# A change to a kernel

A Trainium2 kernel in raw Bass. Each change is traced through the code before it is run; then its result is given, and at the end why.

## The inputs

From the reference program:

~~~python
kernel_name = 'mk_seq_preln_d2_jaxref_r4_5b9f25'
~~~

The reference program's inputs, by name, type and shape:

~~~text
L0_attn_x: float32 [2, 2048, 256]
L0_attn_norm_w: float32 [256]
L0_attn_norm_b: float32 [256]
L0_attn_W_in: float32 [256, 1024]
L0_attn_conv_w: float32 [512, 1, 4]
L0_attn_conv_b: float32 [512]
L0_attn_W_x: float32 [512, 96]
L0_attn_W_dt: float32 [64, 512]
L0_attn_b_dt: float32 [512]
L0_attn_A_log: float32 [512, 16]
L0_attn_D: float32 [512]
L0_attn_W_out: float32 [512, 256]
L0_ffn_sim_matrix: float32 [256, 16]
L0_ffn_gates: float32 [16]
L0_ffn_q_proj: float32 [16, 256, 64]
L0_ffn_k_proj: float32 [16, 256, 64]
L0_ffn_v_proj: float32 [16, 256, 64]
L0_ffn_o_proj: float32 [16, 64, 256]
L1_attn_Wq: float32 [256, 256]
L1_attn_bq: float32 [256]
L1_attn_Wk: float32 [64, 256]
L1_attn_bk: float32 [64]
L1_attn_Wv: float32 [64, 256]
L1_attn_bv: float32 [64]
L1_attn_Wo: float32 [256, 256]
L1_attn_bo: float32 [256]
L1_ffn_q_proj_w: float32 [128, 256]
L1_ffn_router_w: float32 [48, 128]
L1_ffn_aux_keys: float32 [1024, 128]
L1_ffn_aux_values: float32 [1024, 256]
L1_ffn_reliability_mask: float32 [1024]
L1_ffn_unc_w1: float32 [64, 256]
L1_ffn_unc_b1: float32 [64]
L1_ffn_unc_w2: float32 [1, 64]
L1_ffn_unc_b2: float32 [1]
L1_ffn_gate_w1: float32 []
L1_ffn_gate_bias: float32 []
~~~

## The kernel

This version passes the check below. Parts that the changes do not touch are left out, as marked.

~~~python
import numpy as np
import concourse.bass as bass
from concourse import mybir
from contextlib import ExitStack
FP32 = mybir.dt.float32
BF16 = mybir.dt.bfloat16
ALU = mybir.AluOpType
ACT = mybir.ActivationFunctionType
AXIS_X = mybir.AxisListType.X
ds = bass.ds
B, L, D = 2, 2048, 256
T = B * L
TILE = 128
NT = T // TILE
CH = 512
TPC = CH // TILE
NCH = T // CH
CPB = L // CH
KD = D // 128
DI, DTR, NS, KC = 512, 64, 16, 4
NDI = DI // 128
EPS = 1e-5
class Chain:
    def __init__(self, eng, sem, base=0):
        self.eng, self.sem, self.base, self.n = eng, sem, base, 0
    def mark(self, ins):
        ins.then_inc(self.sem, 1)
        self.n += 1
    def wait(self):
        self.eng.wait_ge(self.sem, self.base + self.n)
    def step(self, ins):
        self.mark(ins)
        self.wait()
# ... lines 34 to 37 left out
    def sb(self, name, shape, dt=FP32):
        return self.enter_context(self.nc.sbuf_tensor(f"{self.name}_{name}", shape, dt))
    def ps(self, name, shape, dt=FP32):
        return self.enter_context(self.nc.psum_tensor(f"{self.name}_{name}", shape, dt))
    def sem(self, name):
        self.sems.append(self.nc.alloc_semaphore(f"{self.name}_{name}"))
        return self.sems[-1]
# ... lines 45 to 48 left out
def chunk_layernorm(nc, ch, xin, xout, st, pow_in, pow_out, var_ready, rstd_ready, nth):
    for j in range(TPC):
        ch.mark(nc.vector.bn_stats(st[:, j, 0:6], xin[:, j, :]))
    ch.wait()
    me, mo, ve, vo = (st[:, :, k] for k in (1, 4, 2, 5))
    mean, diff = st[:, :, 6], st[:, :, 7]
    ch.mark(nc.vector.tensor_tensor(mean, me, mo, ALU.add))
    ch.mark(nc.vector.tensor_tensor(diff, me, mo, ALU.subtract))
    ch.step(nc.vector.tensor_tensor(pow_in[:, 0:TPC], ve, vo, ALU.add))
    ch.mark(nc.vector.tensor_scalar(mean, mean, 0.5, None, ALU.mult))
    ch.mark(nc.vector.tensor_tensor(diff, diff, diff, ALU.mult))
    ch.step(nc.vector.tensor_scalar(pow_in[:, 0:TPC], pow_in[:, 0:TPC], 1.0 / D, EPS, ALU.mult, ALU.add))
    nc.vector.scalar_tensor_tensor(pow_in[:, 0:TPC], diff, 0.25, pow_in[:, 0:TPC], ALU.mult, ALU.add).then_inc(var_ready, 1)
    ch.eng.wait_ge(rstd_ready, nth)
    for j in range(TPC):
        ch.mark(nc.vector.tensor_scalar(xout[:, j, :], xin[:, j, :], st[:, j, 6:7], pow_out[:, j:j + 1], ALU.subtract, ALU.mult))
CHUNK_LN_MARKS = TPC + 6 + TPC
def at_least(eng, sem, value):
    if not isinstance(value, int) or value > 0:
        eng.wait_ge(sem, value)
def mamba_front(nc, a):
    with Scope(nc, "front") as s:
        x, xr, xn = (s.sb(n, [128, 2, TPC, D]) for n in ("x", "xr", "xn"))
        st = s.sb("st", [128, 2, TPC, 6])
        mean, var, rstd, both, shift, grow = (s.sb(n, [128, 2, TPC]) for n in ("mean", "var", "rstd", "both", "shift", "grow"))
        sq, diff, mhalf = (s.sb(n, [128, TPC]) for n in ("sq", "diff", "mhalf"))
        ident = s.sb("ident", [128, 128])
        w_in = s.sb("w_in", [128, KD, 2 * DI])
# ... lines 77 to 86 left out
        pT = s.ps("pT", [128, KD, CH])
# ... lines 88 to 90 left out
        w_loaded, in_loaded, xr_out, u_out, g_out, d_out, bc_out = (s.sem(n) for n in (
            "w_loaded", "in_loaded", "xr_out", "u_out", "g_out", "d_out", "bc_out"))
# ... lines 93 to 96 left out
        dbl_psum, dbl_ready, dt_psum, dt_relu, dt_read, exp_ready, log_ready, d_ready = (s.sem(n) for n in (
            "dbl_psum", "dbl_ready", "dt_psum", "dt_relu", "dt_read", "exp_ready", "log_ready", "d_ready"))
        x_view = a["x"].rearrange("(n p) d -> p n d", p=128)
        xr_view = a["xr"].rearrange("(n p) d -> p n d", p=128)
        uT_view, gT_view, dT_view = (a[n].rearrange("(m p) t -> p m t", p=128) for n in ("uT", "gT", "dT"))
        WLOADS = 7
        with nc.Block() as block:
# ... lines 104 to 199 left out
                def statistics(c):
                    dve.wait_ge(x_in[c % 2], (c // 2 + 1) * 16)
                    at_least(dve, scale_ready, c - 1)
                    for j in range(TPC):
                        nc.vector.bn_stats(st[:, c % 2, j, :], x[:, c % 2, j, :]).then_inc(stats_ready, 1)
                def normalize(c):
                    dve.wait_ge(scale_ready, c + 1)
                    at_least(dve, xnT_psum, c - 1)
                    for j in range(TPC):
                        ins = nc.vector.tensor_scalar(xn[:, c % 2, j, :], x[:, c % 2, j, :], mean[:, c % 2, j:j + 1], both[:, c % 2, j:j + 1], ALU.subtract, ALU.mult)
                    ins.then_inc(xn_ready, 1)
# ... lines 211 to 255 left out
                def move_in(c):
                    act.wait_ge(xnT_psum, c + 1)
                    at_least(act, z_psum, (c - 1) * NDI)
                    for k in range(KD):
                        nc.scalar.activation(xnT[:, c % 2, k, :], pT[:, k, :], ACT.Identity, bias=norm_b[:, k:k + 1], scale=norm_w[:, k:k + 1]).then_inc(xnT_ready, 1)
# ... lines 261 to 316 left out
            def _(pe):
# ... lines 318 to 345 left out
                for c in range(NCH):
# ... lines 347 to 350 left out
                    for m in range(NDI):
                        pe.wait_ge(u_ready, c * NDI + m + 1)
                        ins = nc.tensor.matmul(pDBL[0:DTR + 2 * NS, :], w_x[:, m, :], uT[:, m, :], start=(m == 0), stop=(m == NDI - 1))
# ... lines 354 to 364 left out
def selective_scan(nc, a):
# ... lines 366 to 369 left out
    BQ = NS // 4
# ... lines 371 to 374 left out
    with Scope(nc, "scan") as s:
        ident = s.sb("ident", [128, 128])
# ... lines 377 to 389 left out
        unit_in, g_in, y_out = ([s.sem(f"{n}_{par}") for par in ("even", "odd")] for n in ("unit_in", "g_in", "y_out"))
        b_in = [[s.sem(f"b_in_{par}{i}") for i in range(4)] for par in ("even", "odd")]
# ... lines 392 to 394 left out
        dT_view, uT_view, gT_view, yT_view = (a[n].rearrange("(m p) t -> p m t", p=128) for n in ("dT", "uT", "gT", "yT"))
        BC = a["BC"]
        with nc.Block() as block:
            @block.sync
            def _(sp):
# ... lines 400 to 406 left out
                def load_b(u, i):
                    src = BC[i * BQ:(i + 1) * BQ, u * CH:(u + 1) * CH]
# ... lines 409 to 438 left out
            def _(pool):
# ... lines 440 to 444 left out
                for u in range(UNITS):
                    for n in range(NS):
                        pool.wait_ge(du_ready, u + 1)
                        pool.wait_ge(b_in[u % 2][n // BQ], (u // 2 + 1) * 16)
                        G = u * NS + n
# ... lines 450 to 455 left out
            def _(act):
# ... lines 457 to 467 left out
                for k in range(LAST * NDI):
# ... lines 469 to 474 left out
                    if k == 1:
# ... lines 476 to 478 left out
                        nc.scalar.activation(c_t[:].rearrange("p t n -> p (t n)"), hT[:, 1, :], ACT.Copy).then_inc(c_ready, 1)
# ... lines 480 to 485 left out
            def _(dve):
# ... lines 487 to 491 left out
                def keep_state(G):
                    dve.wait_ge(scan_done, (G + 1) * NDI)
                    nc.vector.reduce_max(states[:, G % NS, :], h[:, G % NH, :, CH - 1:CH], AXIS_X).then_inc(state_kept, 1)
# ... lines 495 to 512 left out
            def _(pe):
# ... lines 514 to 520 left out
                def add(i):
# ... lines 522 to 526 left out
                    for m in range(NDI):
                        last = nc.tensor.matmul(y_acc[:, m, tile * 128:(tile + 1) * 128], hcT[:, i % NHC, m * 128:(m + 1) * 128], ident[:],
# ... lines 529 to 536 left out
                for t in range(NT):
                    last = nc.tensor.transpose(hT[:, 1, t * NS:(t + 1) * NS], c_rows[:, t * 128:(t + 1) * 128], ident[0:NS, 0:NS])
                last.then_inc(c_psum, 1)
                added = 0
                for i in range(LAST * TPC):
                    G, tile = divmod(i, TPC)
                    u, n = divmod(G, G_UNIT)
# ... lines 544 to 546 left out
                    ready = u * I_UNIT if u and i % I_UNIT < HOLD else i - 1
                    for _ in range(2):
                        if added < ready:
                            add(added)
                            added += 1
                    if tile == TPC - 1 and n in D_AT:
                        skip(u, D_AT.index(n))
                for i in range(added, LAST * TPC):
                    add(i)
        s.clear()
NE, HD = 16, 64
QKV = 3 * HD
def expert_front(nc, a):
    with Scope(nc, "moe") as s:
        w_out = s.sb("w_out", [128, NDI, D])
        w_qkv = s.sb("w_qkv", [128, KD, NE * QKV])
        sim, sim_sq = s.sb("sim", [128, KD, NE]), s.sb("sim_sq", [128, KD, NE])
        sim_inv, sim_eps = s.sb("sim_inv", [128, NE]), s.sb("sim_eps", [128, NE])
        gate_sig = s.sb("gate_sig", [128, NE])
        expert_no = s.sb("expert_no", [128, NE])
        ident, ones, mhalf = s.sb("ident", [128, 128]), s.sb("ones", [128, 128]), s.sb("mhalf", [128, NE])
        yT, xr = s.sb("yT", [128, NDI, CH]), s.sb("xr", [128, TPC, D])
# ... lines 569 to 681 stand in the diff
                    ch.mark(nc.vector.tensor_scalar(gated[:], logit[:], 0.0, None, ALU.max))
# ... lines 683 to 695 stand in the diff
                        ch.mark(nc.vector.tensor_scalar(fall[:, j, :], expert_no[:], top_f[:, j, 0:1], idle[:, j:j + 1], ALU.is_equal, ALU.mult))
                    for j in range(TPC):
                        ch.mark(nc.vector.tensor_scalar(fall2[:, j, :], expert_no[:], top_f[:, j, 1:2], idle[:, j:j + 1], ALU.is_equal, ALU.mult))
                    ch.wait()
                    ch.step(nc.vector.tensor_tensor(active[:], active[:], fall[:], ALU.add))
                    ch.step(nc.vector.tensor_tensor(active[:], active[:], fall2[:], ALU.add))
                    dve.wait_ge(exp_ready, c + 1)
# ... lines 703 to 804 stand in the diff
                    last.then_inc(xT_psum, 1)
                def logits(c):
                    pe.wait_ge(xT_ready, (c + 1) * KD)
# ... lines 808 to 861 stand in the diff
    GRP = CH // TILE
    SCALE = float(HD) ** -0.5
    KO = NE * HD // 128
    with Scope(nc, "causal") as s:
        ident, above = s.sb("ident", [128, 128]), s.sb("above", [128, 128])
        w_o = s.sb("w_o", [128, KO, D])
        qT, kT = s.sb("qT", [HD, L]), s.sb("kT", [HD, L])
        v, rw, x = s.sb("v", [128, QT, HD]), s.sb("rw", [128, QT, NE]), s.sb("x", [128, QT, D])
        probs = s.sb("probs", [128, 2, L])
        probsT = s.sb("probsT", [128, 2, CH])
        smax, nmax, ssum, rsum = (s.sb(n, [128, QT]) for n in ("smax", "nmax", "ssum", "rsum"))
        attn, mixed = s.sb("attn", [128, 2, HD]), s.sb("mixed", [128, 2, NE, HD])
        mixedT = s.sb("mixedT", [128, KO, TILE])
        pS = s.ps("pS", [128, L])
        pT = s.ps("pT", [128, 2, CH])
        pA, pO = s.ps("pA", [128, CH]), s.ps("pO", [128, CH])
        w_in, qk_in, v_in, rw_in, x_in, x_out = (s.sem(n) for n in ("w_in", "qk_in", "v_in", "rw_in", "x_in", "x_out"))
        (s_psum, masked, max_ready, nmax_ready, exp_done, mT_psum, mT_moved, pT_psum, pT_moved, attn_psum, rsum_ready, attn_ready,
         mix_ready, o_psum, x_ready) = (s.sem(n) for n in (
             "s_psum", "masked", "max_ready", "nmax_ready", "exp_done", "mT_psum", "mT_moved", "pT_psum", "pT_moved", "attn_psum", "rsum_ready",
             "attn_ready", "mix_ready", "o_psum", "x_ready"))
        rw_view, v_view, x1_view, x2_view = (a[n].rearrange("(n p) d -> p n d", p=128) for n in ("rw", "v0", "x1", "x2"))
# ... lines 884 to 893 left out
        assert len(uses) % 2 == 0
        def bank(kind, n):
            return uses.index((kind, n)) % 2
        with nc.Block() as block:
            @block.sync
            def _(sp):
                def load_qk(b):
                    sp.dma_start(qT[:], a["qkT"][0:HD, ds(b * L, L)]).then_inc(qk_in, 16)
                    sp.dma_start(kT[:], a["qkT"][HD:2 * HD, ds(b * L, L)]).then_inc(qk_in, 16)
                def load_v(b):
                    sp.dma_start(v[:], v_view[:, ds(b * QT, QT), :]).then_inc(v_in, 16)
                def load_rw(b):
                    sp.dma_start(rw[:], rw_view[:, ds(b * QT, QT), :]).then_inc(rw_in, 16)
                def load_x(b):
                    sp.dma_start(x[:], x1_view[:, ds(b * QT, QT), :]).then_inc(x_in, 16)
                def store_x(b):
                    n = QT // QUARTERS
                    for i in range(QUARTERS):
                        sp.wait_ge(x_ready, b * QT + (i + 1) * n)
                        sp.dma_start(x2_view[:, ds(b * QT + i * n, n), :], x[:, i * n:(i + 1) * n, :]).then_inc(x_out, 16)
                load_qk(0)
                sp.dma_start(above[:], a["above"]).then_inc(w_in, 16)
                sp.dma_start(ident[:], a["ident"]).then_inc(w_in, 16)
                load_v(0)
                load_rw(0)
                sp.dma_start(w_o[:], a["w_o"].rearrange("(m p) n -> p m n", p=128)).then_inc(w_in, 16)
                load_x(0)
                with sp.Fori(0, B - 1) as b:
# ... lines 922 to 925 left out
                    sp.wait_ge(mix_ready, (b + 1) * QT)
# ... lines 927 to 933 left out
            def _(dve):
                with dve.Fori(0, B) as b:
                    def peak(qt):
# ... lines 937 to 940 left out
                        nc.vector.reduce_max(smax[:, qt:qt + 1], pS[:, 0:(qt + 1) * 128], AXIS_X).then_inc(max_ready, 1)
# ... lines 942 to 979 left out
            def _(act):
# ... lines 981 to 998 left out
            def _(pe):
                with pe.Fori(0, B) as b:
# ... lines 1001 to 1007 left out
                    def bank_free(kind, n):
                        at = uses.index((kind, n)) - 2
                        if at < 0:
                            pe.wait_ge(mT_moved, b * 2 * QT)
                        elif uses[at][0] == "m":
                            pe.wait_ge(mT_moved, b * 2 * QT + uses[at][1] + 1)
                        else:
                            pe.wait_ge(pT_moved, b * PER_B + uses[at][1] + 1)
                    def mixed_transposes(t):
                        pe.wait_ge(mix_ready, b * QT + t + 1)
                        src = mixed[:, t % 2, :, :].rearrange("p e d -> p (e d)")
# ... lines 1019 to 1024 left out
                    def outputs(t, m0, m1):
                        for m in range(m0, m1):
# ... lines 1027 to 1030 left out
                            ins = nc.tensor.matmul(pO[:, 0:D], mixedT[:, m, :], w_o[:, m, :], start=(m == 0), stop=(m == KO - 1))
# ... lines 1032 to 1071 left out
NH, NKV, HW = 16, 4, 16
KVD = NKV * HW
def rotary_front(nc, a):
    with Scope(nc, "rot") as s:
# ... lines 1076 to 1078 left out
        ident, mhalf = s.sb("ident", [128, 128]), s.sb("mhalf", [128, TPC])
# ... lines 1080 to 1083 left out
        x, xh = s.sb("x", [128, 2, TPC, D]), s.sb("xh", [128, TPC, D])
        st, var, rstd = s.sb("st", [128, TPC, 8]), s.sb("var", [128, TPC]), s.sb("rstd", [128, TPC])
        xT = s.sb("xT", [128, 2, KD, CH])
# ... lines 1087 to 1089 left out
        pP = s.ps("pP", [128, 4, CH])
        pT = s.ps("pT", [128, KD, CH])
        pV = s.ps("pV", [128, CH])
        w_in = s.sem("w_in")
# ... lines 1094 to 1096 left out
             "dve_sem", "half_set", "var_ready", "rstd_ready", "xh_ready", "xT_psum", "xT_ready", "p_psum", "straight_ready",
             "crossed_ready", "q_ready", "part0", "part1", "rest_ready", "part2", "v_psum", "v_ready", "parts_out", "v_out"))
        x_view, v_view = (a[n].rearrange("(n p) d -> p n d", p=128) for n in ("x2", "v1"))
        W = D + KVD
        NW = 9
# ... lines 1102 to 1135 left out
                def root(c):
                    pool.wait_ge(var_ready, c + 1)
                    nc.gpsimd.tensor_tensor(rstd[:], var[:], mhalf[:], ALU.pow).then_inc(rstd_ready, 1)
# ... lines 1139 to 1185 left out
                def move_in(c, par):
                    act.wait_ge(xT_psum, c + 1)
                    at_least(act, v_psum, c - 1)
                    for k in range(KD):
                        nc.scalar.activation(xT[:, par, k, :], pT[:, k, :], ACT.Copy).then_inc(xT_ready, 1)
# ... lines 1191 to 1234 left out
def full_attention(nc, a):
    G = NH // NKV
# ... lines 1237 to 1273 left out
        ident, ident_bf = s.sb("ident", [128, 128]), s.sb("ident_bf", [128, 128], BF16)
# ... lines 1275 to 1292 left out
        kmax_in, kexp_in, v_in = ([s.sem(f"{n}_{par}") for par in ("even", "odd")] for n in ("kmax_in", "kexp_in", "v_in"))
# ... lines 1294 to 1296 left out
        peak_ready, parts_ready, split_sem, inv_ready, ctx_ready = (s.sem(n) for n in ("peak_ready", "parts_ready", "split_sem", "inv_ready", "ctx_ready"))
        v_view = a["v1"].rearrange("(n p) d -> p n d", p=128)
# ... lines 1299 to 1466 left out
                def bank_free(item, u, start, end):
                    p = UNIT.index(item) - EB
                    prior, v = (UNIT[p], u) if p >= 0 else (UNIT[p + P_UNIT], u - 1)
                    if (start and p < 0) or gone(prior, start and p >= 0, end and p >= 0):
                        return
                    if prior[0] == "e":
                        at_least(pe, exp_done, v * E_UNIT + prior[1] + 1)
                    elif prior[0] == "row":
                        at_least(pe, row_moved, of_unit(prior, v) * G + prior[1] + 1)
                    else:
                        at_least(pe, out_moved, v)
# ... lines 1478 to 1559 left out
BOT, RD, NK, TOP, UH = 128, 48, 1024, 8, 64
def key_lookup(nc, a):
    KV = NK // 128
    GONE = -3.0e38
    with Scope(nc, "look") as s:
        ident, ones, mhalf = s.sb("ident", [128, 128]), s.sb("ones", [128, 128]), s.sb("mhalf", [128, TPC])
# ... lines 1566 to 1572 left out
        ctxT, xT = s.sb("ctxT", [128, KD, CH]), s.sb("xT", [128, KD, CH])
        x3, xh = s.sb("x3", [128, TPC, D]), s.sb("xh", [128, TPC, D])
        st, var, rstd, st_h = s.sb("st", [128, TPC, 8]), s.sb("var", [128, TPC]), s.sb("rstd", [128, TPC]), s.sb("st_h", [128, TPC, 6])
        query, h1 = s.sb("query", [BOT, CH]), s.sb("h1", [UH, CH])
        top, ntop = s.sb("top", [128, 2, TOP]), s.sb("ntop", [128, 2])
        left, expd, weight = s.sb("left", [128, 2, NK]), s.sb("expd", [128, 2, NK]), s.sb("weight", [128, 2, NK])
# ... lines 1579 to 1582 left out
        mean_v, var_v, tmp_v, logv, gate = (s.sb(n, [128, NT]) for n in ("mean_v", "var_v", "tmp_v", "logv", "gate"))
# ... lines 1584 to 1586 left out
        pT = s.ps("pT", [128, 2, CH])
        pL, pX = s.ps("pL", [128, CH]), s.ps("pX", [128, CH])
        w_in = s.sem("w_in")
        c_in = s.sem("c_in")
        dve_sem, const_set, biased, var_ready, rstd_ready = (s.sem(n) for n in ("dve_sem", "const_set", "biased", "var_ready", "rstd_ready"))
        ctx_psum, xh_psum, wt_psum, ctx_moved, xh_moved, wt_moved = (s.sem(n) for n in ("ctx_psum", "xh_psum", "wt_psum", "ctx_moved", "xh_moved", "wt_moved"))
        x3_psum, query_psum, rq_psum, h1_psum, learn_psum = (s.sem(n) for n in ("x3_psum", "query_psum", "rq_psum", "h1_psum", "learn_psum"))
        x3_ready, xh_ready, query_ready, rq_ready, h1_ready = (s.sem(n) for n in ("x3_ready", "xh_ready", "query_ready", "rq_ready", "h1_ready"))
        s_psum, ntop_ready, left_ready, exp_ready, weight_ready, look_psum, look_ready = (s.sem(n) for n in (
            "s_psum", "ntop_ready", "left_ready", "exp_ready", "weight_ready", "look_psum", "look_ready"))
# ... lines 1597 to 1602 left out
        NW = 16
        HIGH = 64
        with nc.Block() as block:
# ... lines 1606 to 1640 left out
            KEEP_MARKS = TPC + 2
            TILE_MARKS = 2
# ... lines 1643 to 1650 left out
                def normalize(c, base):
                    ch = Chain(dve, dve_sem, base)
                    dve.wait_ge(x3_ready, (c + 1) * TPC)
                    at_least(dve, xh_psum, c)
                    chunk_layernorm(nc, ch, x3, xh, st, var, rstd, var_ready, rstd_ready, c + 1)
                    ch.wait()
                    dve.sem_inc(xh_ready, 1)
                    assert ch.n == CHUNK_LN_MARKS
# ... lines 1659 to 1993 left out
    a['expert_no'] = np.tile(np.arange(16, dtype=np.float32), (128, 1))
# ... lines 1995 to 2031 left out
~~~

## The check

Each version is built for the chip and then run in the instruction-level simulator with its race detector on. The run must end, and the outputs must be finite and agree with the reference within bounds. A version can fail by a data race, a semaphore race, a deadlock, NaN or inf, wrong values, a read of memory that it has not written, or a refusal by the build. The simulator fills memory that was never written with NaN and refuses most reads of bytes that still belong to an earlier tile. The race detector takes semaphore waits and drains, with what follows from them, as order. Queue order serves between TensorE's matmuls and transposes, except in the row-tile case below; on another engine it does not order a compute instruction's write after an earlier compute instruction's read, whatever the distance. It also counts as data races, when nothing orders them, two engines on one PSUM bank and 32-partition quadrant, reads included; two matmuls from different row tiles of one tiling mode into one bank and quadrant; and two Pool instructions in which different Q7 cores both read or both write the same 16 partitions, the cores being counted from each operand's start partition. A wait on an engine's compute instruction covers its earlier compute instructions. Most reads of SBUF or PSUM bytes last written under another tensor's name are refused, padding included.

## Change 1, to the kernel above

~~~diff
--- before.py
+++ after.py
@@ -569,113 +569,139 @@
         x1, xh, sq = s.sb("x1", [128, TPC, D]), s.sb("xh", [128, TPC, D]), s.sb("sq", [128, D])
         st, var, rstd = s.sb("st", [128, TPC, 8]), s.sb("var", [128, TPC]), s.sb("rstd", [128, TPC])
         ssq, ssq_clamped, inv_norm = s.sb("ssq", [128, TPC]), s.sb("ssq_clamped", [128, TPC]), s.sb("inv_norm", [128, TPC])
-        xT = s.sb("xT", [128, KD, CH])
-        logit, gated, active, shifted, expd, rw = (s.sb(n, [128, TPC, NE]) for n in ("logit", "gated", "active", "shifted", "expd", "rw"))
+        xT = s.sb("xT", [128, 2, KD, CH])
+        rw = s.sb("rw", [128, 2, TPC, NE])
+        logit, gated, active, shifted, expd = (s.sb(n, [128, TPC, NE]) for n in ("logit", "gated", "active", "shifted", "expd"))
         top, top_idx, top_f = s.sb("top", [128, TPC, 8]), s.sb("top_idx", [128, TPC, 8], mybir.dt.uint32), s.sb("top_f", [128, TPC, 8])
         fall, fall2 = s.sb("fall", [128, TPC, NE]), s.sb("fall2", [128, TPC, NE])
         gmax, idle, total = s.sb("gmax", [128, TPC]), s.sb("idle", [128, TPC]), s.sb("total", [128, TPC])
         acc = s.sb("acc", [128, TPC, 2, QKV])
-        mixed = s.sb("mixed", [128, TPC, QKV])
+        mixed = s.sb("mixed", [128, 2, TPC, QKV])
         qkT = s.sb("qkT", [128, CH])
         NP = 4
         pP = s.ps("pP", [128, NP, CH])
         pT = s.ps("pT", [128, KD, CH])
         pX = s.ps("pX", [128, CH])
         pQK = s.ps("pQK", [128, CH])
-        w_loaded, y_in, x1_out, rw_out, qk_out, v_out = (s.sem(n) for n in ("w_loaded", "y_in", "x1_out", "rw_out", "qk_out", "v_out"))
-        dve_sem, const_set, sim_ready, ssq_ready = (s.sem(n) for n in ("dve_sem", "const_set", "sim_ready", "ssq_ready"))
-        x1_psum, x1_ready, var_ready, rstd_ready, xh_ready, norm_ready, inv_ready = (s.sem(n) for n in (
-            "x1_psum", "x1_ready", "var_ready", "rstd_ready", "xh_ready", "norm_ready", "inv_ready"))
-        xT_psum, xT_ready, lg_psum, lg_read, shift_ready, exp_ready, rw_ready = (s.sem(n) for n in (
-            "xT_psum", "xT_ready", "lg_psum", "lg_read", "shift_ready", "exp_ready", "rw_ready"))
-        p_psum, p_read, mix_ready, qk_psum, qk_ready, sim_psum, simsq_ready, sig_ready, pow_sim, pow_sim_in = (s.sem(n) for n in (
-            "p_psum", "p_read", "mix_ready", "qk_psum", "qk_ready", "sim_psum", "simsq_ready", "sig_ready", "pow_sim", "pow_sim_in"))
+        sim_in, y_in, w_in, ident_in, aux_in, qkv_in = (s.sem(n) for n in ("sim_in", "y_in", "w_in", "ident_in", "aux_in", "qkv_in"))
+        x1_out, rw_out, qk_out, v_out = (s.sem(n) for n in ("x1_out", "rw_out", "qk_out", "v_out"))
+        const_set, simsq_ready, sim_psum, eps_ready, pow_sim, sim_ready, sig_ready = (s.sem(n) for n in (
+            "const_set", "simsq_ready", "sim_psum", "eps_ready", "pow_sim", "sim_ready", "sig_ready"))
+        x1_psum, x1_ready, ln_step, var_ready, rstd_ready, xh_ready, norm_ready, ssq_ready, inv_ready = (s.sem(n) for n in (
+            "x1_psum", "x1_ready", "ln_step", "var_ready", "rstd_ready", "xh_ready", "norm_ready", "ssq_ready", "inv_ready"))
+        xT_psum, xT_ready, lg_psum, lg_read, gate_step, shift_ready, exp_ready, rw_ready = (s.sem(n) for n in (
+            "xT_psum", "xT_ready", "lg_psum", "lg_read", "gate_step", "shift_ready", "exp_ready", "rw_ready"))
+        p_psum, acc_step, mix_ready, qk_psum, qk_ready = (s.sem(n) for n in ("p_psum", "acc_step", "mix_ready", "qk_psum", "qk_ready"))
         yT_view = a["yT"].rearrange("(m p) t -> p m t", p=128)
         xr_view, x1_view, rw_view, v_view = (a[n].rearrange("(n p) d -> p n d", p=128) for n in ("xr", "x1", "rw", "v0"))
         PAIRS = NE // 2
         BANKS = TPC * PAIRS
-        NW = 7
+        SPLIT = 3
+        LN_STEPS = TPC + 6
+        GATE_A = 3 + 2 * TPC
+        GATE = GATE_A + 7 + 2 * TPC
         with nc.Block() as block:
             @block.sync
             def _(sp):
-                for dst, src in ((ident[:], a["ident"]), (w_out[:], a["W_out"].rearrange("(m p) n -> p m n", p=128)),
-                                 (sim[:], a["sim"].rearrange("(k p) n -> p k n", p=128)),
-                                 (gate_sig[:], a["gates"].broadcast_to([128, NE])),
-                                 (expert_no[:], a["expert_no"]), (w_qkv[:, 0, :], a["w_qkv"][0:128, :]), (w_qkv[:, 1, :], a["w_qkv"][128:256, :])):
-                    sp.dma_start(dst, src).then_inc(w_loaded, 16)
+                def load_y(c):
+                    sp.dma_start(yT[:], yT_view[:, :, c * CH:(c + 1) * CH]).then_inc(y_in, 16)
+                    sp.dma_start(xr[:], xr_view[:, c * TPC:(c + 1) * TPC, :]).then_inc(y_in, 16)
+                def store_x1(c):
+                    sp.wait_ge(x1_ready, (c + 1) * TPC)
+                    sp.dma_start(x1_view[:, c * TPC:(c + 1) * TPC, :], x1[:]).then_inc(x1_out, 16)
+                def store_rw(c):
+                    sp.wait_ge(rw_ready, c + 1)
+                    sp.dma_start(rw_view[:, c * TPC:(c + 1) * TPC, :], rw[:, c % 2, :, :]).then_inc(rw_out, 16)
+                def store_v(c):
+                    sp.wait_ge(mix_ready, (c + 1) * TPC)
+                    sp.dma_start(v_view[:, c * TPC:(c + 1) * TPC, :], mixed[:, c % 2, :, 2 * HD:QKV]).then_inc(v_out, 16)
+                def store_qk(c):
+                    sp.wait_ge(qk_ready, c + 1)
+                    sp.dma_start(a["qkT"][:, c * CH:(c + 1) * CH], qkT[:]).then_inc(qk_out, 16)
+                sp.dma_start(sim[:], a["sim"].rearrange("(k p) n -> p k n", p=128)).then_inc(sim_in, 16)
                 sp.dma_start(yT[:], yT_view[:, :, 0:CH]).then_inc(y_in, 16)
+                sp.dma_start(w_out[:], a["W_out"].rearrange("(m p) n -> p m n", p=128)).then_inc(w_in, 16)
                 sp.dma_start(xr[:], xr_view[:, 0:TPC, :]).then_inc(y_in, 16)
-                def stores(c, more):
-                    sp.wait_ge(x1_ready, (c + 1) * TPC)
-                    sp.dma_start(x1_view[:, ds(c * TPC, TPC), :], x1[:]).then_inc(x1_out, 16)
-                    if more:
-                        sp.dma_start(yT[:], yT_view[:, :, ds((c + 1) * CH, CH)]).then_inc(y_in, 16)
-                        sp.dma_start(xr[:], xr_view[:, ds((c + 1) * TPC, TPC), :]).then_inc(y_in, 16)
-                    sp.wait_ge(rw_ready, c + 1)
-                    sp.dma_start(rw_view[:, ds(c * TPC, TPC), :], rw[:]).then_inc(rw_out, 16)
-                def qkv_stores(c):
-                    sp.wait_ge(mix_ready, (c + 1) * TPC)
-                    sp.dma_start(v_view[:, ds(c * TPC, TPC), :], mixed[:, :, 2 * HD:QKV]).then_inc(v_out, 16)
-                    sp.wait_ge(qk_ready, c + 1)
-                    sp.dma_start(a["qkT"][:, ds(c * CH, CH)], qkT[:]).then_inc(qk_out, 16)
-                stores(0, True)
-                with sp.Fori(1, NCH - 1) as c:
-                    sp.wait_ge(x1_ready, (c + 1) * TPC)
-                    sp.dma_start(x1_view[:, ds(c * TPC, TPC), :], x1[:]).then_inc(x1_out, 16)
-                    sp.dma_start(yT[:], yT_view[:, :, ds((c + 1) * CH, CH)]).then_inc(y_in, 16)
-                    sp.dma_start(xr[:], xr_view[:, ds((c + 1) * TPC, TPC), :]).then_inc(y_in, 16)
-                    qkv_stores(c - 1)
-                    sp.wait_ge(rw_ready, c + 1)
-                    sp.dma_start(rw_view[:, ds(c * TPC, TPC), :], rw[:]).then_inc(rw_out, 16)
-                c = NCH - 1
-                sp.wait_ge(x1_ready, (c + 1) * TPC)
-                sp.dma_start(x1_view[:, ds(c * TPC, TPC), :], x1[:]).then_inc(x1_out, 16)
-                qkv_stores(c - 1)
-                sp.wait_ge(rw_ready, c + 1)
-                sp.dma_start(rw_view[:, ds(c * TPC, TPC), :], rw[:]).then_inc(rw_out, 16)
-                qkv_stores(c)
+                sp.dma_start(ident[:], a["ident"]).then_inc(ident_in, 16)
+                sp.dma_start(gate_sig[:], a["gates"].broadcast_to([128, NE])).then_inc(aux_in, 16)
+                sp.dma_start(expert_no[:], a["expert_no"]).then_inc(aux_in, 16)
+                for k in range(KD):
+                    sp.dma_start(w_qkv[:, k, :], a["w_qkv"][k * 128:(k + 1) * 128, :]).then_inc(qkv_in, 16)
+                store_x1(0)
+                load_y(1)
+                store_rw(0)
+                for c in range(NCH):
+                    if c:
+                        store_qk(c - 1)
+                    if c + 1 < NCH:
+                        store_x1(c + 1)
+                    if c + 2 < NCH:
+                        load_y(c + 2)
+                    store_v(c)
+                    if c + 1 < NCH:
+                        store_rw(c + 1)
+                store_qk(NCH - 1)
                 for sem in (x1_out, rw_out, v_out, qk_out):
                     sp.wait_ge(sem, 16 * NCH)
             @block.gpsimd
             def _(pool):
+                def root(c):
+                    pool.wait_ge(var_ready, c + 1)
+                    nc.gpsimd.tensor_tensor(rstd[:], var[:], mhalf[:, 0:TPC], ALU.pow).then_inc(rstd_ready, 1)
                 nc.gpsimd.memset(mhalf[:], -0.5).then_inc(const_set, 1)
                 nc.gpsimd.memset(ones[:], 1.0).then_inc(const_set, 1)
                 pool.wait_ge(const_set, 2)
-                pool.wait_ge(pow_sim_in, 1)
+                pool.wait_ge(eps_ready, 1)
                 nc.gpsimd.tensor_tensor(sim_inv[:], sim_eps[:], mhalf[:], ALU.pow).then_inc(pow_sim, 1)
-                with pool.Fori(0, NCH) as c:
-                    pool.wait_ge(var_ready, c + 1)
-                    nc.gpsimd.tensor_tensor(rstd[:], var[:], mhalf[:, 0:TPC], ALU.pow).then_inc(rstd_ready, 1)
+                for c in range(NCH):
+                    root(c)
                     pool.wait_ge(ssq_ready, c + 1)
-                    pool.wait_ge(lg_read, c * TPC)
+                    at_least(pool, lg_read, c * TPC)
                     nc.gpsimd.tensor_tensor(inv_norm[:], ssq_clamped[:], mhalf[:, 0:TPC], ALU.pow).then_inc(inv_ready, 1)
-            HEAD = CHUNK_LN_MARKS
-            GATE = 10 + 4 * TPC
-            MIX = 2 * PAIRS * TPC
             @block.vector
             def _(dve):
-                def head(c, base):
-                    ch = Chain(dve, dve_sem, base)
-                    dve.wait_ge(y_in, (c + 1) * 32)
-                    dve.wait_ge(x1_out, c * 16)
-                    for j in range(TPC):
+                def add_x(c, j0):
+                    if j0 == 0:
+                        dve.wait_ge(y_in, (c + 1) * 32)
+                        at_least(dve, x1_out, c * 16)
+                    for j in (j0, j0 + 1):
                         dve.wait_ge(x1_psum, c * TPC + j + 1)
                         nc.vector.tensor_tensor(x1[:, j, :], pX[:, (j % 2) * D:(j % 2 + 1) * D], xr[:, j, :], ALU.add).then_inc(x1_ready, 1)
+                def statistics(c):
+                    ch = Chain(dve, ln_step, c * LN_STEPS)
                     dve.wait_ge(x1_ready, (c + 1) * TPC)
-                    dve.wait_ge(xT_psum, c)
-                    dve.wait_ge(norm_ready, c * TPC)
-                    chunk_layernorm(nc, ch, x1, xh, st, var, rstd, var_ready, rstd_ready, c + 1)
+                    at_least(dve, xh_ready, c * TPC)
+                    for j in range(TPC):
+                        ch.mark(nc.vector.bn_stats(st[:, j, 0:6], x1[:, j, :]))
                     ch.wait()
-                    dve.sem_inc(xh_ready, 1)
-                    assert ch.n == HEAD, ch.n
+                    me, mo, ve, vo = (st[:, :, k] for k in (1, 4, 2, 5))
+                    mean, diff = st[:, :, 6], st[:, :, 7]
+                    at_least(dve, rstd_ready, c)
+                    ch.mark(nc.vector.tensor_tensor(mean, me, mo, ALU.add))
+                    ch.mark(nc.vector.tensor_tensor(diff, me, mo, ALU.subtract))
+                    ch.step(nc.vector.tensor_tensor(var[:], ve, vo, ALU.add))
+                    ch.mark(nc.vector.tensor_scalar(mean, mean, 0.5, None, ALU.mult))
+                    ch.mark(nc.vector.tensor_tensor(diff, diff, diff, ALU.mult))
+                    ch.step(nc.vector.tensor_scalar(var[:], var[:], 1.0 / D, EPS, ALU.mult, ALU.add))
+                    nc.vector.scalar_tensor_tensor(var[:], diff, 0.25, var[:], ALU.mult, ALU.add).then_inc(var_ready, 1)
+                    assert ch.n == LN_STEPS
+                def normalize(c):
+                    dve.wait_ge(rstd_ready, c + 1)
+                    at_least(dve, xT_psum, c)
+                    at_least(dve, norm_ready, c * TPC)
+                    for j in range(TPC):
+                        nc.vector.tensor_scalar(xh[:, j, :], x1[:, j, :], st[:, j, 6:7], rstd[:, j:j + 1], ALU.subtract, ALU.mult).then_inc(xh_ready, 1)
                 def clamp(c):
                     dve.wait_ge(norm_ready, (c + 1) * TPC)
-                    dve.wait_ge(inv_ready, c)
+                    at_least(dve, inv_ready, c)
                     nc.vector.tensor_scalar(ssq_clamped[:], ssq[:], 1e-24, None, ALU.max).then_inc(ssq_ready, 1)
-                def gate(c, base):
-                    ch = Chain(dve, dve_sem, base)
+                def gate_a(c):
+                    ch = Chain(dve, gate_step, c * GATE)
                     dve.wait_ge(lg_psum, c + 1)
                     dve.wait_ge(inv_ready, c + 1)
+                    if c == 0:
+                        dve.wait_ge(sig_ready, 1)
+                    at_least(dve, rw_ready, c)
                     for j in range(TPC):
                         nc.vector.scalar_tensor_tensor(logit[:, j, :], pX[:, j * NE:(j + 1) * NE], inv_norm[:, j:j + 1], gate_sig[:], ALU.mult, ALU.subtract).then_inc(lg_read, 1)
                     dve.wait_ge(lg_read, (c + 1) * TPC)
@@ -683,13 +709,16 @@
                     for j in range(TPC):
                         ch.mark(nc.vector.max(top[:, j, :], logit[:, j, :]))
                     ch.wait()
+                    ch.mark(nc.vector.reduce_max(gmax[:], gated[:], AXIS_X))
                     ch.mark(nc.vector.tensor_scalar(active[:], gated[:], 0.0, None, ALU.is_gt))
-                    ch.mark(nc.vector.reduce_max(gmax[:], gated[:], AXIS_X))
                     for j in range(TPC):
                         ch.mark(nc.vector.max_index(top_idx[:, j, :], top[:, j, :], logit[:, j, :]))
                     ch.wait()
-                    dve.wait_ge(exp_ready, c)
                     nc.vector.tensor_tensor(shifted[:], gated[:], gmax[:, :].unsqueeze(2).broadcast_to([128, TPC, NE]), ALU.subtract).then_inc(shift_ready, 1)
+                    assert ch.n == GATE_A
+                def gate_b(c):
+                    ch = Chain(dve, gate_step, c * GATE + GATE_A)
+                    ch.wait()
                     ch.mark(nc.vector.tensor_scalar(idle[:], gmax[:], 0.0, None, ALU.is_le))
                     ch.step(nc.vector.tensor_copy(top_f[:], top_idx[:]))
                     for j in range(TPC):
@@ -703,102 +732,116 @@
                     ch.step(nc.vector.tensor_tensor(expd[:], expd[:], active[:], ALU.mult))
                     ch.step(nc.vector.reduce_sum(total[:], expd[:], AXIS_X))
                     ch.step(nc.vector.reciprocal(total[:], total[:]))
-                    dve.wait_ge(rw_out, c * 16)
-                    nc.vector.tensor_tensor(rw[:], expd[:], total[:, :].unsqueeze(2).broadcast_to([128, TPC, NE]), ALU.mult).then_inc(rw_ready, 1)
-                    dve.wait_ge(rw_ready, c + 1)
-                    assert ch.n == GATE, ch.n
-                def mix(c, j, base):
-                    ch = Chain(dve, dve_sem, base + j * 2 * PAIRS)
-                    for e in range(NE):
+                    at_least(dve, rw_out, (c - 1) * 16)
+                    nc.vector.tensor_tensor(rw[:, c % 2, :, :], expd[:], total[:, :].unsqueeze(2).broadcast_to([128, TPC, NE]), ALU.mult).then_inc(rw_ready, 1)
+                    assert GATE_A + ch.n == GATE, ch.n
+                def mix(c, j, e0, e1):
+                    first = (c * TPC + j) * NE
+                    if j == 0 and e0 == 0:
+                        dve.wait_ge(rw_ready, c + 1)
+                    for e in range(e0, e1):
                         bank = (j * PAIRS + e // 2) % NP
                         src = pP[:, bank, (e % 2) * QKV:(e % 2 + 1) * QKV]
                         dst = acc[:, j, e % 2, :]
                         if e % 2 == 0:
                             dve.wait_ge(p_psum, c * BANKS + j * PAIRS + e // 2 + 1)
                         if e < 2:
-                            ins = nc.vector.tensor_scalar(dst, src, rw[:, j, e:e + 1], None, ALU.mult)
+                            at_least(dve, mix_ready, (c - 1) * TPC + j + 1)
+                            nc.vector.tensor_scalar(dst, src, rw[:, c % 2, j, e:e + 1], None, ALU.mult).then_inc(acc_step, 1)
                         else:
-                            dve.wait_ge(dve_sem, ch.base + e - 1)
-                            ins = nc.vector.scalar_tensor_tensor(dst, src, rw[:, j, e:e + 1], dst, ALU.mult, ALU.add)
-                        ch.mark(ins)
-                    ch.wait()
-                    if j == 0:
-                        dve.wait_ge(qk_psum, c)
-                        dve.wait_ge(v_out, c * 16)
-                    nc.vector.tensor_tensor(mixed[:, j, :], acc[:, j, 0, :], acc[:, j, 1, :], ALU.add).then_inc(mix_ready, 1)
-                dve.wait_ge(w_loaded, 16 * NW)
+                            dve.wait_ge(acc_step, first + e - 1)
+                            nc.vector.scalar_tensor_tensor(dst, src, rw[:, c % 2, j, e:e + 1], dst, ALU.mult, ALU.add).then_inc(acc_step, 1)
+                    if e1 == NE:
+                        dve.wait_ge(acc_step, first + NE)
+                        if j == 0:
+                            at_least(dve, qk_psum, c - 1)
+                            at_least(dve, v_out, (c - 1) * 16)
+                        nc.vector.tensor_tensor(mixed[:, c % 2, j, :], acc[:, j, 0, :], acc[:, j, 1, :], ALU.add).then_inc(mix_ready, 1)
+                dve.wait_ge(sim_in, 16)
                 nc.vector.tensor_tensor(sim_sq[:], sim[:], sim[:], ALU.mult).then_inc(simsq_ready, 1)
                 dve.wait_ge(sim_psum, 1)
-                nc.vector.tensor_scalar(sim_eps[:], pX[:, 0:NE], 1e-24, None, ALU.max).then_inc(pow_sim_in, 1)
+                nc.vector.tensor_scalar(sim_eps[:], pQK[:, 0:NE], 1e-24, None, ALU.max).then_inc(eps_ready, 1)
+                add_x(0, 0)
                 dve.wait_ge(pow_sim, 1)
                 for k in range(KD):
-                    ins = nc.vector.tensor_tensor(sim[:, k, :], sim[:, k, :], sim_inv[:], ALU.mult)
-                    ins.then_inc(sim_ready, 1)
-                head(0, 0)
+                    nc.vector.tensor_tensor(sim[:, k, :], sim[:, k, :], sim_inv[:], ALU.mult).then_inc(sim_ready, 1)
+                add_x(0, 2)
+                statistics(0)
+                normalize(0)
                 clamp(0)
-                dve.wait_ge(sig_ready, 1)
-                PER = GATE + MIX + HEAD
-                with dve.Fori(0, NCH - 1) as c:
-                    base = HEAD + c * PER
-                    gate(c, base)
-                    mix(c, 0, base + GATE)
-                    mix(c, 1, base + GATE)
-                    head(c + 1, base + GATE + 2 * PAIRS * 2)
-                    mix(c, 2, base + GATE + HEAD)
-                    clamp(c + 1)
-                    mix(c, 3, base + GATE + HEAD)
-                c, base = NCH - 1, HEAD + (NCH - 1) * PER
-                gate(c, base)
-                for j in range(TPC):
-                    mix(c, j, base + GATE)
+                dve.wait_ge(aux_in, 32)
+                gate_a(0)
+                gate_b(0)
+                for c in range(NCH):
+                    more = c + 1 < NCH
+                    mix(c, 0, 0, NE)
+                    if more:
+                        add_x(c + 1, 0)
+                    mix(c, 1, 0, NE)
+                    if more:
+                        add_x(c + 1, 2)
+                        statistics(c + 1)
+                    mix(c, 2, 0, 4)
+                    if more:
+                        normalize(c + 1)
+                    mix(c, 2, 4, NE)
+                    if more:
+                        clamp(c + 1)
+                    mix(c, 3, 0, 2 * SPLIT)
+                    if more:
+                        gate_a(c + 1)
+                    mix(c, 3, 2 * SPLIT, NE)
+                    if more:
+                        gate_b(c + 1)
             @block.scalar
             def _(act):
-                def head(c):
-                    act.wait_ge(xh_ready, c + 1)
-                    act.wait_ge(ssq_ready, c)
+                def squares(c):
+                    at_least(act, ssq_ready, c)
                     for j in range(TPC):
-                        if j:
-                            act.wait_ge(norm_ready, c * TPC + j)
+                        act.wait_ge(xh_ready, c * TPC + j + 1)
+                        at_least(act, norm_ready, c * TPC + j)
                         nc.scalar.activation(sq[:], xh[:, j, :], ACT.Square, accum_out=ssq[:, j:j + 1]).then_inc(norm_ready, 1)
                 def move_in(c):
                     act.wait_ge(xT_psum, c + 1)
-                    act.wait_ge(p_psum, c * BANKS)
+                    at_least(act, p_psum, (c - 1) * BANKS)
                     for k in range(KD):
-                        nc.scalar.activation(xT[:, k, :], pT[:, k, :], ACT.Copy).then_inc(xT_ready, 1)
-                def gate(c):
+                        nc.scalar.activation(xT[:, c % 2, k, :], pT[:, k, :], ACT.Copy).then_inc(xT_ready, 1)
+                def exponent(c):
                     act.wait_ge(shift_ready, c + 1)
-                    act.wait_ge(rw_ready, c)
+                    at_least(act, rw_ready, c)
                     nc.scalar.activation(expd[:], shifted[:], ACT.Exp).then_inc(exp_ready, 1)
-                def qk(c):
+                def move_qk(c):
                     act.wait_ge(qk_psum, c + 1)
-                    act.wait_ge(qk_out, c * 16)
+                    at_least(act, qk_out, c * 16)
                     nc.scalar.activation(qkT[:], pQK[:], ACT.Copy).then_inc(qk_ready, 1)
-                act.wait_ge(w_loaded, 16 * NW)
+                act.wait_ge(aux_in, 32)
                 nc.scalar.activation(gate_sig[:], gate_sig[:], ACT.Sigmoid).then_inc(sig_ready, 1)
-                head(0)
-                with act.Fori(0, NCH - 1) as c:
-                    move_in(c)
-                    gate(c)
-                    head(c + 1)
-                    qk(c)
-                move_in(NCH - 1)
-                gate(NCH - 1)
-                qk(NCH - 1)
+                squares(0)
+                move_in(0)
+                exponent(0)
+                for c in range(NCH):
+                    if c:
+                        move_qk(c - 1)
+                    if c + 1 < NCH:
+                        squares(c + 1)
+                        move_in(c + 1)
+                        exponent(c + 1)
+                move_qk(NCH - 1)
             @block.tensor
             def _(pe):
-                def head_x(c):
-                    pe.wait_ge(y_in, (c + 1) * 32)
-                    pe.wait_ge(lg_read, c * TPC)
-                    for j in range(TPC):
-                        if j == 2:
-                            pe.wait_ge(x1_ready, c * TPC + 2)
+                def head_x(c, j0):
+                    if j0 == 0:
+                        pe.wait_ge(y_in, (c + 1) * 32)
+                        at_least(pe, lg_read, c * TPC)
+                    else:
+                        pe.wait_ge(x1_ready, c * TPC + 2)
+                    for j in (j0, j0 + 1):
                         for m in range(NDI):
                             last = nc.tensor.matmul(pX[:, (j % 2) * D:(j % 2 + 1) * D], yT[:, m, j * 128:(j + 1) * 128], w_out[:, m, :], start=(m == 0), stop=(m == NDI - 1))
-                        if j % 2:
-                            last.then_inc(x1_psum, 2)
+                    last.then_inc(x1_psum, 2)
                 def head_t(c):
-                    pe.wait_ge(xh_ready, c + 1)
-                    pe.wait_ge(xT_ready, c * KD)
+                    pe.wait_ge(xh_ready, (c + 1) * TPC)
+                    at_least(pe, xT_ready, c * KD)
                     for j in range(TPC):
                         for k in range(KD):
                             last = nc.tensor.transpose(pT[:, k, j * 128:(j + 1) * 128], xh[:, j, k * 128:(k + 1) * 128], ident[:])
@@ -808,54 +851,52 @@
                     pe.wait_ge(x1_ready, (c + 1) * TPC)
                     for j in range(TPC):
                         for k in range(KD):
-                            last = nc.tensor.matmul(pX[:, j * NE:(j + 1) * NE], xT[:, k, j * 128:(j + 1) * 128], sim[:, k, :], start=(k == 0), stop=(k == KD - 1))
+                            last = nc.tensor.matmul(pX[:, j * NE:(j + 1) * NE], xT[:, c % 2, k, j * 128:(j + 1) * 128], sim[:, k, :], start=(k == 0), stop=(k == KD - 1))
                     last.then_inc(lg_psum, 1)
-                def products(c, j):
-                    for pr in range(PAIRS):
-                        n = j * PAIRS + pr
-                        bank_free(c, n)
+                def products(c, j, p0, p1):
+                    for pr in range(p0, p1):
+                        n = c * BANKS + j * PAIRS + pr
+                        at_least(pe, acc_step, 2 * (n - NP + 1))
                         for k in range(KD):
-                            last = nc.tensor.matmul(pP[:, n % NP, 0:2 * QKV], xT[:, k, j * 128:(j + 1) * 128], w_qkv[:, k, pr * 2 * QKV:(pr + 1) * 2 * QKV], start=(k == 0), stop=(k == KD - 1))
+                            last = nc.tensor.matmul(pP[:, n % NP, 0:2 * QKV], xT[:, c % 2, k, j * 128:(j + 1) * 128], w_qkv[:, k, pr * 2 * QKV:(pr + 1) * 2 * QKV], start=(k == 0), stop=(k == KD - 1))
                         last.then_inc(p_psum, 1)
-                def bank_free(c, n):
-                    PER = GATE + MIX + HEAD
-                    if n >= NP:
-                        j, pr = divmod(n - NP, PAIRS)
-                        past_head = HEAD if (j >= 2) else 0
-                        if isinstance(c, int) and c == NCH - 1:
-                            past_head = 0
-                        pe.wait_ge(dve_sem, HEAD + c * PER + GATE + past_head + j * 2 * PAIRS + 2 * pr + 2)
-                    else:
-                        pe.wait_ge(mix_ready, c * TPC)
-                def qk(c):
+                def turn_qk(c):
                     pe.wait_ge(mix_ready, (c + 1) * TPC)
-                    pe.wait_ge(qk_ready, c)
+                    at_least(pe, qk_ready, c)
                     for j in range(TPC):
-                        last = nc.tensor.transpose(pQK[:, j * 128:(j + 1) * 128], mixed[:, j, 0:128], ident[:])
+                        last = nc.tensor.transpose(pQK[:, j * 128:(j + 1) * 128], mixed[:, c % 2, j, 0:128], ident[:])
                     last.then_inc(qk_psum, 1)
-                pe.wait_ge(w_loaded, 16 * NW)
                 pe.wait_ge(const_set, 2)
                 pe.wait_ge(simsq_ready, 1)
                 for k in range(KD):
-                    last = nc.tensor.matmul(pX[:, 0:NE], ones[:], sim_sq[:, k, :], start=(k == 0), stop=(k == KD - 1))
+                    last = nc.tensor.matmul(pQK[:, 0:NE], ones[:], sim_sq[:, k, :], start=(k == 0), stop=(k == KD - 1))
                 last.then_inc(sim_psum, 1)
+                pe.wait_ge(w_in, 16)
+                head_x(0, 0)
+                head_x(0, 2)
+                pe.wait_ge(ident_in, 16)
+                head_t(0)
                 pe.wait_ge(sim_ready, KD)
-                head_x(0)
-                head_t(0)
-                with pe.Fori(0, NCH - 1) as c:
-                    logits(c)
-                    products(c, 0)
-                    products(c, 1)
-                    head_x(c + 1)
-                    products(c, 2)
-                    head_t(c + 1)
-                    products(c, 3)
-                    qk(c)
-                c = NCH - 1
-                logits(c)
-                for j in range(TPC):
-                    products(c, j)
-                qk(c)
+                logits(0)
+                pe.wait_ge(qkv_in, 16 * KD)
+                for c in range(NCH):
+                    more = c + 1 < NCH
+                    products(c, 0, 0, PAIRS)
+                    if more:
+                        head_x(c + 1, 0)
+                    if c:
+                        turn_qk(c - 1)
+                    products(c, 1, 0, PAIRS)
+                    if more:
+                        head_x(c + 1, 2)
+                    products(c, 2, 0, PAIRS)
+                    if more:
+                        head_t(c + 1)
+                    products(c, 3, 0, SPLIT)
+                    if more:
+                        logits(c + 1)
+                    products(c, 3, SPLIT, PAIRS)
+                turn_qk(NCH - 1)
         s.clear()
 def causal_attention(nc, a):
     QT = L // TILE
~~~

### Trace

1. Hunks, all in `expert_front`, with TPC=4, NCH=8, KD=2, PAIRS=8, BANKS=32, NP=4, SPLIT=3.
- Buffers: `xT`, `rw`, `mixed` get a parity dimension; semaphores are split.
- SP: per-tensor load semaphores, unrolled stores.
- Pool: unrolled.
- DVE: `head` becomes `add_x`, `statistics`, `normalize`; `gate` becomes `gate_a`, `gate_b`; `mix` counts on `acc_step`; `sim_eps` reads `pQK`.
- ACT: per-tile `xh_ready` waits, new order.
- PE: `head_x` halves, `products` ranges, the sim matmul goes to `pQK`, `turn_qk(c - 1)` is delayed.

2. Mark counts. `statistics`: 4+3+3 = 10 = LN_STEPS. `gate_a`: `gated`, 4 `max`, `gmax`, `active`, 4 `max_index` = 11 = 3+8. `gate_b`: `idle`, `top_f`, 4+4 fall, 2 active, expd, total, reciprocal = 15; 11+15 = 26 = GATE, matching the old 10+4·4. The asserts hold.

3. Load semaphores. `y_in` gets two DMAs per chunk and is waited at (c+1)·32. `load_y(c + 2)` follows `store_x1(c + 1)`, which waits `x1_ready` (c+2)·4, so the DVE adds that read `xr` are done, and through `x1_psum` the PE reads of `yT`. Both waits at (c+2)·32 lie before those adds. `aux_in` 32 and `qkv_in` 32 are full counts. `ident_in` precedes `head_t(0)`, `w_in` precedes `head_x(0, 0)`.

4. Store semaphores: can two stores be in flight under a partial wait? `x1_out`: `store_x1(c+1)` follows `add_x(c+1)`, which waited `x1_out` (c+1)·16. Single flight. `qk_out`: `move_qk(c)` waits c·16 before `qk_ready`, single flight as well.
`rw_out`: `gate_b(c)` waits (c-1)·16. c=2 waits 16. By then `store_rw(0)` is issued, and `store_rw(1)` needs only `rw_ready` 2, raised by `gate_b(1)`, which waited nothing on `rw_out` (value 0 is skipped). SP never waits `rw_out` between the two. So is `store_rw(0)` complete before `store_rw(1)` is issued? Look for a chain: the only waits on `rw_out` are in `gate_b` and the final one. `gate_b(2)` is the first, and nothing orders it before `store_rw(1)` is issued. The Trainium skill, "DMA: Bandwidth & Descriptors", states that with two DMAs in flight on one semaphore a wait can pass before the first has landed, since the later one's engine completions fill the count, and that completion is not FIFO per issuing engine. The value 16 can be met by increments of `store_rw(0)` or `store_rw(1)`. In general: `gate_b(c)` waits (c-1)·16 while store c-2 and store c-1 may both be outstanding; the old code waited c·16 with one store outstanding.

5. Does another DMA's completion cover it? `store_qk(0)`, `store_x1(2)` come after `store_rw(0)` on SP and are waited on their own semaphores, but the same page says a later DMA's semaphore says nothing in general about an earlier DMA's engines. The wait at 16 stays ambiguous.

6. `v_out` has the same form. `mix(c, 0)` waits (c-1)·16; c=2 waits 16. `store_v(1)` needs `mix_ready` 8, given by the end of `mix(1, 3)`, which precedes `mix(2, 0)`; no wait on `v_out` stands between `store_v(0)` and `store_v(1)`. Second ambiguous wait, guarding `mixed[:, 0]`. On DVE `gate_b(2)` runs at the end of trip c=1 and `mix(2, 0)` in trip c=2, so `rw_out` is met first. On SP trip c=1 issues `store_v(1)`, after `store_rw(1)` of trip 0. The passing code gives such buffers even/odd semaphores elsewhere (`y_out`, `unit_in`); here one semaphore serves both slots.

7. PSUM `pP`. `products` n waits `acc_step` 2(n-3): n=4 waits 2, both reads of bank 0 for n=0; n=32 waits 58, covering n=28 (marks 57, 58). n=255 waits 504. Reads wait `p_psum` n+1. Bank (j·8+e//2)%4 equals n%4 as 32 is a multiple of 4. Closed.

8. `pX`, one bank. `head_x(c+1, 0)` waits `lg_read` (c+1)·4; `add_x` waits on `x1_psum`, raised by 2 after both tiles; `head_x(·, 2)` waits `x1_ready` c·4+2; `logits` waits (c+1)·4. No overlap. `pQK`: DVE reads it for `sim_eps` before everything that leads to `mix_ready` 4, which `turn_qk(0)` waits. Later turns wait `qk_ready` c.

9. Deadlock search, trip c. PE `products(c,0)` pr=4 needs `mix(c,0)` e<2, which needs `gate_b(c)` from the earlier trip. `add_x(c+1,0)` needs `head_x(c+1,0)`, needing `y_in` (c+2)·32: `load_y(c+1)` sits in SP trip c-1 behind `store_qk(c-2)` and `store_x1(c)`, both earlier. `x1_out` (c+1)·16 is from the same trip. `normalize(c+1)` follows `mix(c,2,0,4)`; PE `products(c,2)` pr=7 needs `mix(c,2)` e up to 7, after `normalize`, which needs `xT_psum` c+1 (old) and `norm_ready` (c+1)·4 (old). `clamp(c+1)` needs `squares(c+1)`, behind `move_qk(c-1)`, needing `turn_qk(c-1)` (early in PE trip c) and `qk_out` from `store_qk(c-2)`. `products(c,3,0,3)` needs `mix(c,2)` done to e=13; then `logits(c+1)` needs `move_in(c+1)`; `gate_a(c+1)` follows `mix(c,3,0,6)`, which needs only pr 0..2. SP trip c: `store_qk(c-1)` precedes `store_x1(c+1)`; `add_x(c+2,0)` needs it a trip later. No cycle.

10. Same-engine hazards on DVE. `st` rewrite waits `xh_ready` c·4; `var` waits `rstd_ready` c. Pool rewrites `rstd` after `var_ready` c+1, downstream of that `xh_ready` wait. `x1` rewrite in `add_x(c+1)` against `normalize(c)` reads: `head_x(c+1)` follows `lg_read`, after `head_t(c)`'s `xh_ready` wait. `gate_a` waits `rw_ready` c, which covers `gate_b(c-1)` and, through `exp_ready`, ACT's read of `shifted`; the removed `exp_ready` wait is thus replaced. `gate_b` reads `gmax` after the chain wait. `acc` rewrite waits `mix_ready` (c-1)·4+j+1. `rw[:, c % 2]` rewrite against `mix(c-2)` reads: covered by `acc_step` waits in `mix(c-1)`.

11. ACT and the rest. `xT[:, c % 2]` waits `p_psum` (c-1)·32, covering `products(c-2)` and `logits(c-2)`. `sq` chains on `norm_ready`; `ssq` waits `ssq_ready` c. `mixed` waits `qk_psum` c-1, which is `turn_qk(c-2)`. `sim` rescale follows `sim_psum` and `simsq_ready`. Space growth is about 7 KiB per partition on roughly 90 KiB, no concern.

12. Weighing. Counts, banks and progress close. The open faults are `at_least(dve, rw_out, (c - 1) * 16)` and the matching `v_out` wait: from c=2 each value can be met by either of two unordered stores on one semaphore. The consequence would be a rewrite of `rw[:, 0]` unordered with `store_rw(0)`, but the ambiguous wait comes before that write, so the forecast is a semaphore race, likely flagged when `store_rw(1)` increments `rw_out` or at `gate_b(2)`'s wait for 16; a data-race report on `rw` is the second reading.

Verdict before the run: it fails with a semaphore race (chance of passing: 14 in 100).

### Result

The version failed with a semaphore race.

~~~text
SemaphoreRace: DVE (I-13738) waits for semaphore $109 moe_v_out >= 16, which can be met by SP (I-12990) (incremented it to 16) and also by SP (I-13000) (incremented it to 32): on hardware the wait may pass after either.
~~~

## Trying a fix

Step 6 found it: `moe_v_out` at 16 is the wait in `mix(2, 0)`, and I-12990 and I-13000 are `store_v(0)` and `store_v(1)`. Step 4 names the same slip on `rw_out`. Having SP await each earlier store keeps one in flight, without new semaphores.

~~~diff
--- before.py
+++ after.py
@@ -612,7 +612,9 @@
                 def store_rw(c):
                     sp.wait_ge(rw_ready, c + 1)
+                    at_least(sp, rw_out, c * 16)
                     sp.dma_start(rw_view[:, c * TPC:(c + 1) * TPC, :], rw[:, c % 2, :, :]).then_inc(rw_out, 16)
                 def store_v(c):
                     sp.wait_ge(mix_ready, (c + 1) * TPC)
+                    at_least(sp, v_out, c * 16)
                     sp.dma_start(v_view[:, c * TPC:(c + 1) * TPC, :], mixed[:, c % 2, :, 2 * HD:QKV]).then_inc(v_out, 16)
                 def store_qk(c):
~~~

Store c is now issued only after its semaphore holds c * 16, so its increments follow all those that DVE's wait for (c - 1) * 16 counts. The new waits rest only on stores already issued, so they add no cycle. Buffers and counts stay as they were. What remains is a second fault hidden behind this one, since the message falls at the third chunk; the other semaphores and buffers, recounted, look closed. Chance of passing: 88 in 100.

The patched version passed the check.

The run confirms that the patch cures the fault: the report on `v_out` is gone and no other follows; the patched version was not run on a chip. Both parities of `rw` and `mixed` stay, but `store_rw(c)` and `store_v(c)` now wait for the store before them, and SP's later DMAs wait behind that. This gives up the overlap of two stores of one kind. The `rw_out` wait was not tested alone. It was likely no second slip, against what the try says of step 4, so the new wait in `store_rw` may not be needed.

## Why change 1 failed

The deciding rule is in the Trainium skill, "DMA: Bandwidth & Descriptors": each engine of a DMA adds 1, so a later DMA's early engines can fill the count. An increment that a wait does not count is safe once it is ordered after the wait or after the increments counted; the repair supplies the second order. A chip is exposed too, since DVE could overwrite `mixed[:, 0]` while `store_v(0)` still reads it (not run).

The passing kernel waited `v_out` at `c * 16`, the total of every store issued, ahead of the `mix_ready` increments that release the next store.

The trace in hindsight. The forecast of a semaphore race was right. Step 6 found the cause but ranked it second. Its "so `rw_out` is met first" is true of the order of the waits on DVE; what is false is step 12's forecast that the report would come when `store_rw(1)` increments `rw_out` or at the wait in `gate_b(2)`, since the message names `v_out`.

Step 5 is false in "says nothing in general": the page says this of a later one-engine DMA, and that an increment lands after earlier writes of its engine. These 128-partition DMAs use 16 engines. `store_x1(1)` follows `store_rw(0)`, and `add_x(2, 0)` waits `x1_out` 32 before `gate_b(2)`, which likely covers the `rw_out` wait of step 4 (not run alone). Step 4's "may both be outstanding" and step 12's "each value can be met by either" are then false for `rw_out`. `store_v(0)` has no such cover, since `add_x(3, 0)` follows `mix(2, 0, 0, NE)`.

Step 9's search for a cycle holds, as the patched version ran to its end. The "roughly 90 KiB" of step 11 is too high: the buffers of `expert_front` come to about 68 KiB per partition before the change, and its conclusion stands.

To carry over. When a stored buffer is double-buffered and its store wait drops from `c * 16` to `(c - 1) * 16`, check whether the next store can already be in flight on the same semaphore. To rank such waits, check whether the waiter has already waited in full on a later DMA that the same engine issued (SP here) and that runs on the same 16 engines.
